# A change to a kernel

A Trainium2 kernel in raw Bass. Each change is traced through the code before it is run; then its result is given, and at the end why.

## The inputs

The reference program's inputs, by name, type and shape:

~~~text
x: float32 [6250, 128]
src: int32 [200000]
dst: int32 [200000]
edge_weight: float32 [200000]
L0_gnn_weight: float32 [3, 128, 128]
L0_gnn_w_ih: float32 [384, 128]
L0_gnn_w_hh: float32 [384, 128]
L0_gnn_b_ih: float32 [384]
L0_gnn_b_hh: float32 [384]
L1_gnn_W0: float32 [128, 128]
L1_gnn_b0: float32 [128]
L1_gnn_W1: float32 [128, 128]
L1_gnn_b1: float32 [128]
L1_gnn_W2: float32 [128, 128]
L1_gnn_b2: float32 [128]
~~~

## The kernel

This version passes the check below. Parts that the changes do not touch are left out, as marked.

~~~python
from contextlib import ExitStack
import concourse.bass as bass
from concourse import mybir
F32 = mybir.dt.float32
I32 = mybir.dt.int32
F16 = mybir.dt.float16
BF16 = mybir.dt.bfloat16
ALU = mybir.AluOpType
ACT = mybir.ActivationFunctionType
P = 128
N_NODES = 6250
N_EDGES = 200000
N_LAYERS = 3
EPS = 1e-5
NORM_BOUND = 12.0
TINY = 2.0 ** -100
EXPONENT = 0x7F800000
MAGNITUDE = 0x7FFFFFFF
ONE_EXP = 1 << 23
BIAS = 127
HALF_TOP = 14
TILES = -(-N_NODES // P)
NODES = TILES * P
FULL = N_NODES // P
TAIL = N_NODES - FULL * P
GROUPS = 14
GW = NODES // GROUPS
SUB = GW // 4
PARTS = GW // SUB
STRIPS = NODES // SUB
SLABS = 7
SH = TILES // SLABS
ROW = TILES * SUB
SIZE = STRIPS * P * ROW
WIN = 2
SLOTS = P
SHARE = SLOTS // WIN
LANES = 112
GATHERS = NODES // WIN // LANES
WINDOWS = GATHERS * LANES
FOREIGN = P
PREPS = 4
PG = GATHERS // PREPS
BATCH = 8
BUFS = 4
WPARTS = 3
STRIP_BATCHES = SUB // WIN // BATCH
STRIPS_PER_GATHER = WIN * LANES // SUB
BATCHES_PER_GATHER = STRIPS_PER_GATHER * STRIP_BATCHES
EB = 125
BLOCKS = N_EDGES // EB
CHUNK = 4
CHUNKS = [(c, min(CHUNK, TILES - c)) for c in range(0, TILES, CHUNK)]
NC = len(CHUNKS)
def gnn_program(nc, x, src, dst, firsts, edge_weight, gnn_w, w_ih, w_hh, b_ih, b_hh,
                W0, b0, W1, b1, W2, b2, out):
    ctx = ExitStack()
    with ctx:
        def sb(name, shape, dt=F32):
            return ctx.enter_context(nc.sbuf_tensor(name, shape, dt))
        def sem(name):
            return ctx.enter_context(nc.semaphore(name))
        adj_w = nc.dram_tensor("adj_w", [SIZE + P], F32).ap()
        adj_c = nc.dram_tensor("adj_c", [SIZE + P], F32).ap()
        adj_h = nc.dram_tensor("adj_h", [SIZE], F16).ap()
        def strip_rows(adj):
            return adj[0:SIZE].rearrange("(u p e) -> u p e", p=P, e=ROW)
        def strips(adj):
            return adj[0:SIZE].rearrange("(u p h c) -> p u h c", p=P, h=TILES, c=SUB)
        xT = sb("xT", [P, NODES])
        shared = sb("shared", [P, NODES + 6 * GW])
        KINDS = 2 + WIN
        transposed = shared[:, 0:KINDS * LANES].rearrange("p (k w) -> p k w", k=KINDS)
        columns = shared[:, KINDS * LANES:KINDS * LANES + (2 + WPARTS * WIN) * LANES].bitcast(BF16)\
            .rearrange("p (b k w) -> p b k w", b=2, k=2 + WPARTS * WIN)
        resT = shared[:, 0:NODES]
        def gate_buffer(i):
            return shared[:, NODES + i * GW:NODES + (i + 1) * GW]
        Y = sb("Y", [P, TILES, P])
# ... lines 80 to 102 left out
        unscale = sb("unscale", [P, 1], I32)
        bases = sb("bases", [LANES, GATHERS])
        n_blocks = sb("n_blocks", [LANES, GATHERS])
        in_block = sb("in_block", [LANES, GATHERS])
        block_i = sb("block_i", [LANES, GATHERS], I32)
        starts = sb("starts", [LANES, GATHERS])
        starts_i = sb("starts_i", [LANES, GATHERS], I32)
        below = sb("below", [LANES, WIN + 1, GATHERS])
        places = sb("places", [LANES, WIN, GATHERS])
        degrees = sb("degrees", [LANES, WIN, GATHERS])
        take = sb("take", [LANES, WIN, GATHERS + 2])
        take_i = sb("take_i", [LANES, WIN, GATHERS + 2], I32)
        take_now = sb("take_now", [LANES, WIN], I32)
        slot_lo = sb("slot_lo", [LANES, WIN, GATHERS + 1])
        slot_hi = sb("slot_hi", [LANES, WIN, GATHERS + 1])
        disorder = sb("disorder", [LANES, PREPS])
        covered = sb("covered", [LANES, 2])
# ... lines 120 to 144 left out
        ps = ctx.enter_context(nc.psum_tensor("ps", [P, 8, 512], F32))
# ... lines 146 to 157 left out
        s_setv = sem("s_setv")
# ... lines 159 to 171 left out
        s_var = sem("s_var")
        s_std = sem("s_std")
        s_rec = sem("s_rec")
        s_spread = sem("s_spread")
        s_norm = sem("s_norm")
        s_res = sem("s_res")
        s_outp = sem("s_outp")
        s_outa = sem("s_outa")
        s_sc = sem("s_sc")
        s_bnd = sem("s_bnd")
        s_yh = sem("s_yh")
        s_mark = sem("s_mark")
        s_tops = sem("s_tops")
        s_out = sem("s_out")
        s_first = sem("s_first")
        s_pv = sem("s_pv")
        s_rows = [sem(f"s_rows{c}") for c in range(PREPS)]
        s_wdst = [sem(f"s_wdst{c}") for c in range(PREPS)]
        s_take = sem("s_take")
        s_wsrc = sem("s_wsrc")
        s_wwgt = sem("s_wwgt")
        s_key = sem("s_key")
        s_cov = sem("s_cov")
        s_flag = sem("s_flag")
        s_colp = sem("s_colp")
        s_cola = sem("s_cola")
        s_colv = sem("s_colv")
        s_hot = sem("s_hot")
        s_zero_hot = sem("s_zero_hot")
        s_hotw = sem("s_hotw")
        s_bmm = sem("s_bmm")
        s_bev = sem("s_bev")
        s_strip = [sem("s_strip0"), sem("s_strip1")]
        s_sfree = sem("s_sfree")
        s_built = sem("s_built")
        s_mark_dve = sem("s_mark_dve")
        s_mark_pool = sem("s_mark_pool")
        s_mark_pe = sem("s_mark_pe")
        GV = 5
        BV = 19
        N_IN = 17
        N_CONST = 20
        AHEAD = 2
        KEY_STEPS = 7
        COL_STEPS = 2 * WPARTS
        KEYS_AT = 2
        SOURCES_AT = 4
        TRANSPOSE_AT = 5
        WEIGHTS_AT = 10
        COLUMNS_AT = 12
        BLOCK_STEPS, START_STEPS, DEGREE_STEPS = PG + 2, 4, 9
        order = [("block", 0)]
        for c in range(1, PREPS):
            order += [("block", c), ("start", c - 1)] + ([("degree", c - 2)] if c > 1 else [])
        order += [("start", PREPS - 1), ("degree", PREPS - 2), ("degree", PREPS - 1)]
        BLOCKS_READY, STARTS_READY, steps = {}, {}, 1
        for kind, c in order:
            steps += {"block": BLOCK_STEPS, "start": START_STEPS, "degree": DEGREE_STEPS}[kind]
            if kind != "degree":
                (BLOCKS_READY if kind == "block" else STARTS_READY)[c] = steps
        PREP_ALL = steps + 9
        START = 1
        FREE = 2
        SC = 9
        SET0 = 1
        SET_ALL = SET0 + NC + 3 + 1
        ring_flat = ring[:, :, :, :, :].rearrange("p s u h c -> p (s u h c)")
        def prep(i, dt=F32, width=GATHERS * SLOTS):
            v = ring_flat[0:LANES, i * GATHERS * SLOTS:i * GATHERS * SLOTS + width]
            return v if dt == F32 else v.bitcast(dt)
        def by_window(v, width=SLOTS):
            return v.rearrange("p (g e) -> p g e", e=width)
        strip_w = ring_flat[:, 0:2 * ROW].rearrange("p (b h c) -> p b h c", b=2, h=TILES)
        strip_h = ring_flat[:, 2 * ROW:3 * ROW].bitcast(F16).rearrange("p (b h c) -> p b h c", b=2, h=TILES)
        y_flat = Y[:, :, :].rearrange("p t f -> p (t f)")
        def buffer_of(par, k):
            return (par * BATCHES_PER_GATHER + k) % BUFS
        def hots(start, width):
            return y_flat[:, start:start + BUFS * BATCH * width // 2].bitcast(BF16)\
                .rearrange("p (b x w) -> p b x w", b=BUFS, w=BATCH)
        hot_lo = hots(0, P)
        after_lo = BUFS * BATCH * P // 2
        hot_key = hots(after_lo, TILES)
        after_key = after_lo + BUFS * BATCH * TILES // 2
        hot_weight = ring_flat[:, 3 * ROW:3 * ROW + BUFS * BATCH * WPARTS * WIN * TILES // 2].bitcast(BF16)\
            .rearrange("p (b x w) -> p b x w", b=BUFS, w=BATCH)
        def weigh(engine, par, k, first, n):
            lanes, cols = slice(k * BATCH, (k + 1) * BATCH), slice(first * WIN, (first + n) * WIN)
            buf = buffer_of(par, k)
            key = hot_key[:, buf, :, :].rearrange("p (o x) w -> p o x w", o=1)
            weight = columns[:, par, 2 + cols.start:2 + cols.stop, lanes].rearrange("p c (o w) -> p c o w", o=1)
            out = hot_weight[:, buf, cols.start * TILES:cols.stop * TILES, :].rearrange("p (c x) w -> p c x w", x=TILES)
            return engine.tensor_tensor(out, key.to_broadcast([P, n * WIN, TILES, BATCH]),
                                        weight.to_broadcast([P, n * WIN, TILES, BATCH]), ALU.mult)
        def stage(i, dt=F32):
            v = y_flat[0:LANES, after_key + i * SLOTS:after_key + (i + 1) * SLOTS]
            return v if dt == F32 else v.bitcast(dt)
        src_now, key_now, lo_now, int_now, from_lo, to_hi = range(6)
        weights_now = (6, 7)
        COLUMN_BANK = 4 * ((TRANSPOSE_AT + 1) % 2)
        ring_h = ring_flat[:, 0:SLABS * GW * SH // 2].bitcast(F16).rearrange(
# ... lines 273 to 276 left out
        def group(t, g):
            return t[:, bass.ds(g * GW, GW)]
        def tile_cols(t, n=1):
            return slice(t * P, (t + n) * P)
        block = ctx.enter_context(nc.Block())
        @block.sync
        def _(sp):
# ... lines 284 to 295 left out
            with sp.If(fits):
                with sp.Fori(0, GATHERS) as t:
                    for b in range(STRIPS_PER_GATHER):
                        u = STRIPS_PER_GATHER * t + b
# ... lines 300 to 304 left out
                        sp.wait_ge(s_strip[b], 32 * (t + 1))
                        sp.sem_inc(s_sfree, 1)
            with sp.Else():
                sp.wait_ge(s_zfill, 1)
# ... lines 309 to 312 left out
                with sp.Fori(0, BLOCKS) as b:
# ... lines 314 to 316 left out
                    for k, (t, a) in enumerate(cols):
                        sp.dma_start(t[:, :], a[edges].rearrange("(p o) -> p o", o=1)).then_inc(s_ld[k], 16)
                    for k, (t, a) in enumerate(((src_r, src), (dst_r, dst), (w_r, edge_weight))):
                        sp.dma_start(t[:, :], a[edges].rearrange("(o e) -> o e", o=1).to_broadcast([EB, EB]))\
                          .then_inc(s_ld[2 + k], 16)
                sp.wait_ge(s_scattered, START + BLOCKS)
            sp.sem_inc(s_built, 1)
            def stream(adj, dest, first):
                with sp.Fori(0, N_LAYERS) as l:
                    with sp.Fori(0, GROUPS) as g:
                        n = (first + l) * GROUPS + g
                        for s in range(SLABS):
                            sp.wait_ge(s_used, SLABS * n + s + 1)
                            sp.dma_start(dest[:, s, :, :, :],
                                         strips(adj)[:, bass.ds(PARTS * g, PARTS), s * SH:(s + 1) * SH, :])\
                              .then_inc(s_slab[s], 16)
# ... lines 333 to 346 left out
        def _(pool):
# ... lines 348 to 363 left out
            pool.memset(x_tops[:, :], NORM_BOUND).then_inc(s_const, 1)
            pool.iota(bases[:, :], pattern=[[WIN * LANES, GATHERS]], base=0, channel_multiplier=WIN,
                      allow_small_or_imprecise_dtypes=True).then_inc(s_const, 1)
            pool.iota(iota_lo[:, :, :], pattern=[[1, P], [0, BATCH]], base=0, channel_multiplier=0,
                      allow_small_or_imprecise_dtypes=True).then_inc(s_const, 1)
            pool.iota(iota_key[:, :, :], pattern=[[1, TILES], [0, BATCH]], base=-FOREIGN, channel_multiplier=0,
                      allow_small_or_imprecise_dtypes=True).then_inc(s_const, 1)
            pool.iota(slot_iota[:, :], pattern=[[1, SHARE]], base=0, channel_multiplier=0,
                      allow_small_or_imprecise_dtypes=True).then_inc(s_const, 1)
            pool.memset(ones[:, :], 1.0).then_inc(s_const, 1)
            pool.memset(take[:, :, :], 0.0).then_inc(s_const, 1)
            pool.memset(slot_lo[:, :, :], 0.0).then_inc(s_const, 1)
            pool.memset(slot_hi[:, :, :], 0.0).then_inc(s_const, 1)
            rows = by_window(prep(3, I32, GATHERS * EB), EB)
            def gather_blocks(c):
                pool.wait_ge(s_pv, BLOCKS_READY[c])
                for g in range(c * PG, (c + 1) * PG):
                    pool.indirect_dma_start(out=rows[:, g, :], out_offset=None, in_=dst.rearrange("(b e) -> b e", e=EB),
                                            in_offset=bass.IndirectOffsetOnAxis(ap=block_i[:, g:g + 1], axis=0))\
                        .then_inc(s_rows[c], 16)
            def gather_destinations(c):
                pool.wait_ge(s_pv, STARTS_READY[c])
                for g in range(c * PG, (c + 1) * PG):
                    pool.indirect_dma_start(out=by_window(prep(1, I32))[:, g, :], out_offset=None,
                                            in_=dst.rearrange("(e o) -> e o", o=1),
                                            in_offset=bass.IndirectOffsetOnAxis(ap=starts_i[:, g:g + 1], axis=0))\
                        .then_inc(s_wdst[c], 16)
            gather_blocks(0)
            for c in range(1, PREPS):
                gather_blocks(c)
                gather_destinations(c - 1)
            gather_destinations(PREPS - 1)
            pool.wait_ge(s_flag, 1)
            fits = pool.value_load(flag[0:1, 0:1], min_val=0, max_val=1)
            with pool.If(fits):
                def gather(arr, dt, to, s):
                    for d in range(WIN):
                        pool.indirect_dma_start(out=stage(to[d], dt)[:, d * SHARE:(d + 1) * SHARE], out_offset=None,
                                                in_=arr.rearrange("(e o) -> e o", o=1),
                                                in_offset=bass.IndirectOffsetOnAxis(ap=take_now[:, d:d + 1], axis=0))\
                            .then_inc(s, 16)
                def gather_sources(t):
                    pool.tensor_copy(take_now[:, :].rearrange("p (d o) -> p d o", o=1), take_i[:, :, bass.ds(t, 1)])\
                        .then_inc(s_take, 1)
                    pool.wait_ge(s_take, t + 1)
                    pool.sem_inc(s_mark_pool, 1)
                    gather(src, I32, (src_now, src_now), s_wsrc)
                pool.wait_ge(s_pv, PREP_ALL)
                pool.wait_ge(s_setp, NC)
                pool.memset(stage(weights_now[0]), 0.0).then_inc(s_zero_hot, 1)
                pool.memset(stage(weights_now[1]), 0.0).then_inc(s_zero_hot, 1)
                pool.wait_ge(s_zero_hot, 2)
                gather_sources(0)
                gather(edge_weight, F32, weights_now, s_wwgt)
                pool.wait_ge(s_key, KEY_STEPS)
                pool.wait_ge(s_colp, 1)
                pool.wait_ge(s_wwgt, 16 * WIN)
                gather_sources(1)
                gather(edge_weight, F32, weights_now, s_wwgt)
                with pool.Fori(0, GATHERS // 2) as i:
                    for par in range(2):
                        t = 2 * i + par
                        pool.wait_ge(s_colv, COL_STEPS * (t + 1))
                        for k in range(BATCHES_PER_GATHER):
                            if k == SOURCES_AT:
                                pool.wait_ge(s_key, KEY_STEPS * (t + 2))
                                pool.wait_ge(s_wwgt, 16 * WIN * (t + 2))
                                pool.sem_inc(s_mark_pool, 1)
                                gather_sources(t + 2)
                            if k == WEIGHTS_AT:
                                pool.wait_ge(s_colp, t + 2)
                                pool.sem_inc(s_mark_pool, 1)
                                gather(edge_weight, F32, weights_now, s_wwgt)
            with pool.Else():
                pool.wait_ge(s_zero, 16 * 2 * STRIPS)
                with pool.Fori(0, BLOCKS) as b:
                    pool.wait_ge(s_bv, START + BV * (b + 1))
                    pool.sem_inc(s_mark_pool, 1)
                    for adj, val, s in ((adj_w, w_sum, s_scw), (adj_c, count, s_scc)):
                        pool.indirect_dma_start(out=adj.rearrange("(e o) -> e o", o=1),
                                                out_offset=bass.IndirectOffsetOnAxis(ap=cell[:, 0:1], axis=0),
                                                in_=val[:, :], in_offset=None, compute_op=ALU.add).then_inc(s, 16)
                    pool.wait_ge(s_scw, 16 * (b + 1))
                    pool.wait_ge(s_scc, 16 * (b + 1))
                    pool.sem_inc(s_scattered, 1)
        @block.tensor
        def _(pe):
            pe.sem_inc(s_used, SLABS)
            pe.sem_inc(s_evac, FREE)
            pe.sem_inc(s_gate, FREE)
            for s in (s_gv, s_rz, s_n, s_ye, s_bv, s_scattered):
                pe.sem_inc(s, START)
            pe.sem_inc(s_bmm, BUFS)
            pe.sem_inc(s_bev, 2 * 2)
            pe.sem_inc(s_sfree, AHEAD)
            pe.sem_inc(s_cent, AHEAD)
            pe.wait_ge(s_const, N_CONST)
            pe.wait_ge(s_in, 16 * N_IN)
            for j, (c, n) in enumerate(CHUNKS):
                if j >= 2:
                    pe.wait_ge(s_setv, SET0 + j - 1)
                for k in range(n):
                    mm = pe.transpose(ps[:, 6 + j % 2, k * P:(k + 1) * P], Y[:, c + k, :], ident[:, :])
                mm.then_inc(s_setp, 1)
            for j in range(9):
                mm = pe.transpose(ps[:, j // 4, (j % 4) * P:(j % 4 + 1) * P], w_raw[:, j, :], ident[:, :])
            mm.then_inc(s_setp, 1)
            def node_major(layer, w):
                for j, (c, n) in enumerate(CHUNKS):
                    pe.wait_ge(s_ye, START + NC * layer + max(j - 1, 0))
                    for k in range(n):
                        mm = pe.matmul(ps[:, 6 + j % 2, k * P:(k + 1) * P], xT[:, tile_cols(c + k)], w,
                                       start=True, stop=True)
                    mm.then_inc(s_yp, 1)
                pe.wait_ge(s_ye, START + NC * layer + NC)
                pe.sem_inc(s_mark_pe, 1)
            def aggregate(n, bank, last=True):
                pe.wait_ge(s_evac, n + 1)
                for s in range(SLABS):
                    pe.wait_ge(s_slab[s], 16 * (n + 1))
                    for k in range(SH):
                        h = s * SH + k
                        mm = pe.matmul(ps[:, bank, 0:GW], Y[:, h, :], ring[:, s, :, k, :],
                                       start=(h == 0), stop=(last and h == TILES - 1))
                    mm.then_inc(s_used, 1)
            def gates(n, par, g):
                xg = xT[:, bass.ds(g * GW, GW)]
                pe.wait_ge(s_evac, FREE + n + 1)
                pe.wait_ge(s_rz, START + 2 * n)
                pe.wait_ge(s_gv, START + GV * n)
                for bank, c in ((2, 0), (3, 1)):
                    pe.matmul(ps[:, bank, 0:GW], wT[:, c, :], aggS[par], start=True, stop=False)
                    pe.matmul(ps[:, bank, 0:GW], wT[:, 3 + c, :], xg, start=False, stop=True)
                pe.matmul(ps[:, 4, 0:GW], wT[:, 2, :], aggS[par], start=True, stop=True)
                pe.matmul(ps[:, 5, 0:GW], wT[:, 5, :], xg, start=True, stop=True).then_inc(s_gate, 1)
# ... lines 499 to 505 left out
            with pe.If(fits):
                def slots_to_partitions(t, bank):
                    pe.wait_ge(s_key, KEY_STEPS * (t + 1))
                    pe.wait_ge(s_wwgt, 16 * WIN * (t + 1))
                    for kind, v in enumerate((key_now, lo_now) + weights_now):
                        mm = pe.transpose(ps[:, bank, kind * LANES:(kind + 1) * LANES], stage(v), ident[0:LANES, 0:LANES])
                    mm.then_inc(s_colp, 1)
                slots_to_partitions(0, COLUMN_BANK)
                pe.wait_ge(s_cola, 1)
                with pe.Fori(0, GATHERS // 2) as i:
                    for par in range(2):
                        t = 2 * i + par
                        for k in range(BATCHES_PER_GATHER):
                            n = BATCHES_PER_GATHER * t + k
                            bank, buf = 4 * (k % 2), buffer_of(par, k)
                            pe.wait_ge(s_bev, 2 * (n + 1))
# ... lines 522 to 524 left out
                            if k == TRANSPOSE_AT + 1:
                                pe.wait_ge(s_cola, t + 2)
                            pe.wait_ge(s_hot, 3 * n + 3)
                            for w in range(BATCH):
# ... lines 529 to 532 left out
                            for w in range(BATCH):
                                sums = ps[:, bank + WIN + w // 4, w % 4 * WIN * TILES:(w % 4 + 1) * WIN * TILES]
                                for part in range(WPARTS):
                                    cols = slice(part * WIN * TILES, (part + 1) * WIN * TILES)
                                    mm = pe.matmul(sums, hot_lo[:, buf, :, w], hot_weight[:, buf, cols, w],
                                                   start=(part == 0), stop=(part == WPARTS - 1))
                            mm.then_inc(s_bmm, 1)
            pe.wait_ge(s_built, 1)
# ... lines 541 to 577 left out
            with pe.If(fits):
                with pe.Fori(0, N_LAYERS) as l:
# ... lines 580 to 593 left out
                    pe.wait_ge(s_ye, START + NC * layer + NC)
                    pe.sem_inc(s_mark_pe, 1)
                    with pe.Fori(0, GROUPS // 2) as i:
                        for par in range(2):
                            n = n0 + 2 * i + par
                            pe.wait_ge(s_evac, n + 1)
                            for s in range(SLABS):
                                pe.wait_ge(s_slab[s], 16 * (n + 1))
                                for k in range(SH):
                                    for part in (Y_high, Y_low):
                                        mm = pe.matmul(ps[:, par, 0:GW], part[:, s * SH + k, :], ring_h[:, s, :, k, :],
                                                       start=(s == 0 and k == 0 and part is Y_high), stop=False)
                                mm.then_inc(s_used, 1)
                            pe.matmul(ps[:, par, 0:GW], wcur[:, :], group(xT, 2 * i + par),
# ... lines 608 to 630 left out
        def _(act):
# ... lines 632 to 645 left out
            def evac(n, par):
                act.wait_ge(s_used, SLABS * (n + 2))
                act.wait_ge(s_gate, n + 1)
                act.activation(aggS[par], ps[:, par, 0:GW], ACT.Copy).then_inc(s_evac, 1)
            def update(n):
                act.wait_ge(s_gate, FREE + n + 1)
                act.wait_ge(s_gv, START + GV * n)
                act.activation(r_t, ps[:, 2, 0:GW], ACT.Sigmoid, bias=brz[:, 0:1]).then_inc(s_rz, 1)
                act.activation(z_t, ps[:, 3, 0:GW], ACT.Sigmoid, bias=brz[:, 1:2]).then_inc(s_rz, 1)
                act.wait_ge(s_gv, START + GV * n + 2)
                act.activation(n_t, t_t, ACT.Tanh).then_inc(s_n, 1)
            act.wait_ge(s_flag, 1)
            fits = act.value_load(flag[0:1, 0:1], min_val=0, max_val=1)
            with act.If(fits):
                def take_columns(t):
                    act.wait_ge(s_colp, t + 1)
                    act.activation(transposed,
                                   ps[:, COLUMN_BANK, 0:KINDS * LANES].rearrange("p (k w) -> p k w", k=KINDS), ACT.Copy)\
                       .then_inc(s_cola, 1)
                take_columns(0)
                with act.Fori(0, GATHERS // 2) as i:
                    for par in range(2):
                        t = 2 * i + par
                        for k in range(BATCHES_PER_GATHER):
                            if k == TRANSPOSE_AT:
                                act.wait_ge(s_colv, COL_STEPS * (t + 1))
                                take_columns(t + 1)
                            n = BATCHES_PER_GATHER * t + k
                            b, part = divmod(k, STRIP_BATCHES)
                            if part == 0:
                                act.wait_ge(s_sfree, STRIPS_PER_GATHER * t + b + 1)
                            act.wait_ge(s_bmm, BUFS + n + 1)
                            bank = 4 * (k % 2)
                            cols = slice(part * BATCH * WIN, (part + 1) * BATCH * WIN)
                            act.activation(strip_h[:, b, :, cols].rearrange("p h (w d) -> p d w h", d=WIN),
                                           ps[:, bank:bank + 2, 0:BATCH * TILES].rearrange("p d (w h) -> p d w h", h=TILES),
# ... lines 682 to 699 left out
            def layer_norm(which):
                with act.Fori(0, GROUPS) as g:
                    act.wait_ge(s_cent, AHEAD + which * GROUPS + g + 1)
                    act.activation(group(y_flat, g), group(xT, g), ACT.Square).then_inc(s_sq, 1)
                act.wait_ge(s_var, which + 1)
                act.activation(y_flat[:, 0:GW], ps[:, 2, 0:GW], ACT.Sqrt, bias=eps_t[:, 0:1]).then_inc(s_std, 1)
# ... lines 706 to 738 left out
        def _(dve):
            dve.memset(Y[:, FULL, :], 0.0).then_inc(s_setv, 1)
            dve.wait_ge(s_const, N_CONST)
            prepared = [0]
            def prep_step(ins):
                prepared[0] += 1
                ins.then_inc(s_pv, 1)
                dve.wait_ge(s_pv, prepared[0])
            dve.wait_ge(s_first, 16)
            firsts_f = prep(5, F32, BLOCKS)
            prep_step(dve.tensor_copy(firsts_f, prep(4, I32, BLOCKS)))
            rows = by_window(prep(3, I32, GATHERS * EB), EB)
            def base_of(part, width):
                return bases[:, part].rearrange("p (g o) -> p g o", o=1).to_broadcast([LANES, PG, width])
            def prepare_block(c, part):
                for g in range(c * PG, (c + 1) * PG):
                    prep_step(dve.tensor_scalar(prep(0, F32, BLOCKS), firsts_f, bases[:, g:g + 1], 0.0, ALU.is_lt,
                                                ALU.add, accum_out=n_blocks[:, g:g + 1]))
                prep_step(dve.tensor_scalar(n_blocks[:, part], n_blocks[:, part], -1.0, 0.0, ALU.add, ALU.max))
                prep_step(dve.tensor_copy(block_i[:, part], n_blocks[:, part]))
            def prepare_start(c, part):
                dve.wait_ge(s_rows[c], 16 * PG)
                less = by_window(prep(4, F32, PG * EB), EB)
                prep_step(dve.tensor_tensor(less, rows[:, part, :], base_of(part, EB), ALU.is_lt))
                prep_step(dve.tensor_reduce(in_block[:, part], less, mybir.AxisListType.X, ALU.add))
                prep_step(dve.scalar_tensor_tensor(out=starts[:, part], in0=n_blocks[:, part], scalar=float(EB),
                                                   in1=in_block[:, part], op0=ALU.mult, op1=ALU.add))
                prep_step(dve.tensor_scalar(starts_i[:, part], starts[:, part], float(N_EDGES - SLOTS), None, ALU.min))
            def prepare_degree(c, part):
                dve.wait_ge(s_wdst[c], 16 * PG)
                rel, less = by_window(prep(2, F32, PG * SLOTS)), by_window(prep(4, F32, PG * SLOTS))
                prep_step(dve.tensor_tensor(rel, by_window(prep(1, I32))[:, part, :], base_of(part, SLOTS),
                                            ALU.subtract))
                for d in range(WIN + 1):
                    prep_step(dve.tensor_scalar(less, rel, float(d), None, ALU.is_lt))
                    prep_step(dve.tensor_reduce(below[:, d, part], less, mybir.AxisListType.X, ALU.add))
                falls = less[:, :, 0:SLOTS - 1]
                prep_step(dve.tensor_tensor(falls, rel[:, :, 0:SLOTS - 1], rel[:, :, 1:SLOTS], ALU.is_gt))
                prep_step(dve.tensor_scalar(falls, falls, 1.0, 0.0, ALU.mult, ALU.add, accum_out=disorder[:, c:c + 1]))
            for kind, c in order:
                part = slice(c * PG, (c + 1) * PG)
                {"block": prepare_block, "start": prepare_start, "degree": prepare_degree}[kind](c, part)
            real = slice(0, GATHERS)
            prep_step(dve.tensor_scalar(starts[:, :], starts[:, :], float(N_EDGES - SLOTS), None, ALU.min))
            prep_step(dve.tensor_tensor(places[:, :, :], below[:, 0:WIN, :],
                                        starts[:, :].rearrange("p (o g) -> p o g", o=1)
                                        .to_broadcast([LANES, WIN, GATHERS]), ALU.add))
            prep_step(dve.tensor_tensor(degrees[:, :, :], below[:, 1:WIN + 1, :], below[:, 0:WIN, :], ALU.subtract))
            prep_step(dve.tensor_scalar(take[:, :, real], places[:, :, :], float(N_EDGES - SHARE), None, ALU.min))
            prep_step(dve.tensor_copy(take_i[:, :, :], take[:, :, :]))
            prep_step(dve.tensor_tensor(slot_lo[:, :, real], places[:, :, :], take[:, :, real], ALU.subtract))
            prep_step(dve.tensor_tensor(slot_hi[:, :, real], slot_lo[:, :, real], degrees[:, :, :], ALU.add))
            prep_step(dve.tensor_scalar(degrees[:, :, :], degrees[:, :, :], float(SHARE), 0.0, ALU.min, ALU.add,
                                        accum_out=covered[:, 0:1]))
            prep_step(dve.tensor_scalar(disorder[:, :], disorder[:, :], float(-1), 0.0, ALU.mult, ALU.add,
                                        accum_out=covered[:, 1:2]))
            assert prepared[0] == PREP_ALL
            dve.wait_ge(s_cov, 1)
            dve.tensor_scalar(flag[:, :], ps[0:1, 4, 0:1], float(N_EDGES), None, ALU.is_equal).then_inc(s_flag, 1)
            dve.wait_ge(s_flag, 1)
            dve.wait_ge(s_setp, NC + 1)
            dve.tensor_tensor(brz[:, :], bih[:, 0:2], bhh[:, 0:2], ALU.add).then_inc(s_setv, 1)
            fits = dve.value_load(flag[0:1, 0:1], min_val=0, max_val=1)
            with dve.If(fits):
                def by_share(v):
                    return v.rearrange("p (d e) -> p d e", e=SHARE)
                def make_keys(t):
                    made = [0]
                    def key_step(ins):
                        made[0] += 1
                        ins.then_inc(s_key, 1)
                        dve.wait_ge(s_key, KEY_STEPS * t + made[0])
                    def edge_of(bounds):
                        return bounds[:, :, bass.ds(t, 1)].to_broadcast([LANES, WIN, SHARE])
                    slot = slot_iota[:, :].rearrange("p (o e) -> p o e", o=1).to_broadcast([LANES, WIN, SHARE])
                    key_step(dve.tensor_tensor(by_share(stage(from_lo)), slot, edge_of(slot_lo), ALU.is_ge))
                    key_step(dve.tensor_tensor(by_share(stage(to_hi)), slot, edge_of(slot_hi), ALU.is_lt))
                    key_step(dve.tensor_tensor(stage(to_hi), stage(to_hi), stage(from_lo), ALU.mult))
                    dve.wait_ge(s_wsrc, 16 * WIN * (t + 1))
                    key_step(dve.tensor_scalar(stage(int_now, I32), stage(src_now, I32), 7, None,
                                               ALU.logical_shift_right))
                    key_step(dve.scalar_tensor_tensor(out=stage(key_now), in0=stage(to_hi), scalar=float(-FOREIGN),
                                                      in1=stage(int_now, I32), op0=ALU.mult, op1=ALU.add))
                    key_step(dve.tensor_scalar(stage(int_now, I32), stage(src_now, I32), P - 1, None, ALU.bitwise_and))
                    key_step(dve.tensor_copy(stage(lo_now), stage(int_now, I32)))
                    assert made[0] == KEY_STEPS
                def make_columns(t, par):
                    made = [0]
                    def col_step(ins):
                        made[0] += 1
                        ins.then_inc(s_colv, 1)
                        dve.wait_ge(s_colv, COL_STEPS * t + made[0])
                    dve.wait_ge(s_cola, t + 1)
                    rest = transposed[:, 2:KINDS, :]
                    col_step(dve.tensor_copy(columns[:, par, 0:2, :], transposed[:, 0:2, :]))
                    for p in range(WPARTS):
                        part = columns[:, par, 2 + p * WIN:2 + (p + 1) * WIN, :]
                        col_step(dve.tensor_copy(part, rest))
                        if p < WPARTS - 1:
                            col_step(dve.tensor_tensor(rest, rest, part, ALU.subtract))
                    assert made[0] == COL_STEPS
                make_keys(0)
                make_columns(0, 0)
                with dve.Fori(0, GATHERS // 2) as i:
                    for par in range(2):
                        t = 2 * i + par
                        for k in range(BATCHES_PER_GATHER):
                            if k == KEYS_AT:
                                dve.wait_ge(s_colp, t + 1)
                                make_keys(t + 1)
                            if k == COLUMNS_AT:
                                make_columns(t + 1, 1 - par)
                            n = BATCHES_PER_GATHER * t + k
                            dve.wait_ge(s_bmm, n + 1)
                            for hot, iota, kind in ((hot_key, iota_key, 0), (hot_lo, iota_lo, 1)):
                                values = columns[:, par, kind, k * BATCH:(k + 1) * BATCH]\
                                    .rearrange("p (o w) -> p o w", o=1).to_broadcast(list(iota.shape))
                                dve.tensor_tensor(hot[:, buffer_of(par, k), :, :], iota[:, :, :], values, ALU.is_equal)\
                                   .then_inc(s_hot, 1)
                            dve.wait_ge(s_hot, 3 * n + 1)
                            weigh(dve, par, k, 0, WPARTS).then_inc(s_hot, 1)
                dve.wait_ge(s_wsrc, 16 * WIN * (GATHERS + 2))
                dve.wait_ge(s_wwgt, 16 * WIN * (GATHERS + 2))
            with dve.Else():
                dve.memset(ring_flat[:, 0:ROW], 0.0).then_inc(s_zfill, 1)
                with dve.Fori(0, BLOCKS) as b:
                    for s in s_ld:
                        dve.wait_ge(s, 16 * (b + 1))
                    dve.wait_ge(s_scattered, START + b)
                    done = [0]
                    def step(ins):
                        done[0] += 1
                        ins.then_inc(s_bv, 1)
                        if done[0] < BV:
                            dve.wait_ge(s_bv, START + BV * b + done[0])
                    strip, major, minor, col, rep, keep, m1, m2 = (scal[:, i:i + 1] for i in range(8))
                    step(dve.tensor_scalar(same[:, :], src_r[:, :], src_c[:, 0:1], None, ALU.is_equal))
                    step(dve.scalar_tensor_tensor(out=both[:, :], in0=dst_r[:, :], scalar=dst_c[:, 0:1], in1=same[:, :],
                                                  op0=ALU.is_equal, op1=ALU.mult))
                    for other, acc in ((w_r, w_sum), (both, count), (earlier, n_before)):
                        step(dve.tensor_tensor_reduce(junk[:, :], both[:, :], other[:, :], 1.0, 0.0, ALU.mult, ALU.add,
                                                      acc[:, :]))
                    step(dve.tensor_scalar(lo_i[:, :], src_c[:, :], P - 1, None, ALU.bitwise_and))
                    step(dve.tensor_scalar(hi_i[:, :], src_c[:, :], 7, None, ALU.logical_shift_right))
                    step(dve.tensor_scalar(m1, dst_c[:, :], 1.0, None, ALU.mult))
                    step(dve.tensor_scalar(tjunk[:, :], thresholds[:, :], m1, 0.0, ALU.is_le, ALU.add,
                                           accum_out=strip))
                    step(dve.scalar_tensor_tensor(out=major, in0=strip, scalar=float(P), in1=lo_i[:, :],
                                                  op0=ALU.mult, op1=ALU.add))
                    step(dve.scalar_tensor_tensor(out=col, in0=strip, scalar=float(-SUB), in1=dst_c[:, :],
                                                  op0=ALU.mult, op1=ALU.add))
                    step(dve.scalar_tensor_tensor(out=minor, in0=hi_i[:, :], scalar=float(SUB), in1=col,
                                                  op0=ALU.mult, op1=ALU.add))
                    step(dve.tensor_scalar(rep, n_before[:, :], 0.0, None, ALU.is_gt))
                    step(dve.tensor_scalar(keep, n_before[:, :], 0.0, None, ALU.is_equal))
                    step(dve.tensor_scalar(m1, major, float(ROW), keep, ALU.mult, ALU.mult))
                    step(dve.scalar_tensor_tensor(out=part_i[:, 0:1], in0=rep, scalar=float(SIZE), in1=m1,
                                                  op0=ALU.mult, op1=ALU.add))
                    step(dve.tensor_scalar(m2, minor, keep, None, ALU.mult))
                    step(dve.scalar_tensor_tensor(out=part_i[:, 1:2], in0=rep, scalar=row_id[:, 0:1], in1=m2,
                                                  op0=ALU.mult, op1=ALU.add))
                    dve.sem_inc(s_mark_dve, 1)
                    step(dve.tensor_tensor(cell[:, :], part_i[:, 0:1], part_i[:, 1:2], ALU.add))
                    assert done[0] == BV
            dve.wait_ge(s_built, 1)
            dve.wait_ge(s_setv, SET_ALL)
            dve.tensor_copy(resT, xT[:, :]).then_inc(s_setv, 1)
            dve.wait_ge(s_setv, SET_ALL + 1)
            def take_node_major(layer):
                for j, (c, n) in enumerate(CHUNKS):
                    dve.wait_ge(s_yp, NC * layer + j + 1)
                    dve.tensor_copy(Y[:, c:c + n, :], ps[:, 6 + j % 2, 0:n * P].rearrange("p (c f) -> p c f", f=P))\
                       .then_inc(s_ye, 1)
            with dve.Fori(0, N_LAYERS) as l:
                take_node_major(l)
                with dve.Fori(0, GROUPS) as g:
# ... lines 915 to 924 left out
                    dve.wait_ge(s_n, START + n + 1)
                    dve.tensor_tensor(xg, xg, n_t, ALU.subtract).then_inc(s_gv, 1)
                    dve.wait_ge(s_gv, START + GV * n + 3)
                    dve.wait_ge(s_rz, START + 2 * n + 2)
# ... lines 929 to 931 left out
            def layer_norm(which):
                with dve.Fori(0, GROUPS) as g:
                    dve.tensor_tensor(group(xT, g), group(xT, g), group(resT, g), ALU.add).then_inc(s_sum, 1)
                with dve.Fori(0, GROUPS // 2) as i:
                    for par in range(2):
                        g = 2 * i + par
                        dve.wait_ge(s_mean, which * GROUPS + g + 1)
                        dve.tensor_tensor(group(xT, g), group(xT, g), ps[:, par, 0:GW], ALU.subtract)\
                           .then_inc(s_cent, 1)
                dve.wait_ge(s_std, which + 1)
# ... lines 942 to 947 left out
            with dve.If(fits):
                with dve.Fori(0, N_LAYERS) as l:
                    layer = N_LAYERS + l
                    dve.wait_ge(s_evac, FREE + layer * GROUPS)
                    scaled = [0]
                    def sc_step(ins, wait=True):
                        scaled[0] += 1
                        ins.then_inc(s_sc, 1)
                        if wait:
                            dve.wait_ge(s_sc, SC * l + scaled[0])
                    def one(t):
                        return t[:, bass.ds(2 * N_LAYERS + l, 1), :].rearrange("p o f -> p (o f)")
# ... lines 960 to 970 left out
                    sc_step(dve.tensor_copy(bcur[:, :], bg[:, bass.ds(l, 1)]), wait=False)
                    assert scaled[0] == SC
                    for j, (c, n) in enumerate(CHUNKS):
                        dve.wait_ge(s_yh, NC * l + j + 1)
                        dve.tensor_tensor(Y_low[:, c:c + n, :],
                                          ps[:, 4 + j % 4, 0:n * P].rearrange("p (t f) -> p t f", f=P),
                                          Y_high[:, c:c + n, :], ALU.subtract).then_inc(s_ye, 1)
                    with dve.Fori(0, GROUPS) as g:
                        dve.wait_ge(s_evac, FREE + layer * GROUPS + g + 1)
                        dve.sem_inc(s_mark, 1)
                        dve.tensor_reduce(x_tops[:, bass.ds(g, 1)], group(xT, g), mybir.AxisListType.X, ALU.max)\
                           .then_inc(s_tops, 1)
# ... lines 983 to 992 left out
_INS = ['x', 'src', 'dst', 'firsts', 'edge_weight', 'L0_gnn_weight', 'L0_gnn_w_ih', 'L0_gnn_w_hh', 'L0_gnn_b_ih', 'L0_gnn_b_hh',
        'L1_gnn_W0', 'L1_gnn_b0', 'L1_gnn_W1', 'L1_gnn_b1', 'L1_gnn_W2', 'L1_gnn_b2']
def kernel(**inputs):
# ... lines 996 to 1002 left out
    for name in _INS:
        a = _np.ascontiguousarray(inputs[name])
        arrays[f"in_{name}"] = a
        args.append(nc.dram_tensor(f"in_{name}", a.shape, _mybir.dt.from_np(a.dtype), kind="ExternalInput").ap())
    args.append(nc.dram_tensor("out_0", (N_NODES, P), _mybir.dt.float32, kind="ExternalOutput").ap())
# ... lines 1008 to 1011 left out
~~~

## The check

Each version is built for the chip and then run in the instruction-level simulator with its race detector on. The run must end, and the outputs must be finite and agree with the reference within bounds. A version can fail by a data race, a semaphore race, a deadlock, NaN or inf, wrong values, a read of memory that it has not written, or a refusal by the build. The simulator fills memory that was never written with NaN and refuses most reads of bytes that still belong to an earlier tile.

## Change 1, to the kernel above

~~~diff
--- before.py
+++ after.py
@@ -215,10 +215,7 @@
         KEY_STEPS = 7
         COL_STEPS = 2 * WPARTS
         KEYS_AT = 2
-        SOURCES_AT = 4
         TRANSPOSE_AT = 5
-        WEIGHTS_AT = 10
-        COLUMNS_AT = 12
         BLOCK_STEPS, START_STEPS, DEGREE_STEPS = PG + 2, 4, 9
         order = [("block", 0)]
         for c in range(1, PREPS):
@@ -408,6 +405,23 @@
                     pool.wait_ge(s_take, t + 1)
                     pool.sem_inc(s_mark_pool, 1)
                     gather(src, I32, (src_now, src_now), s_wsrc)
+                def make_columns(t, par):
+                    made = [0]
+                    def col_step(ins):
+                        made[0] += 1
+                        ins.then_inc(s_colv, 1)
+                        pool.wait_ge(s_colv, COL_STEPS * t + made[0])
+                        pool.sem_inc(s_mark_pool, 1)
+                    pool.wait_ge(s_cola, t + 1)
+                    pool.sem_inc(s_mark_pool, 1)
+                    rest = transposed[:, 2:KINDS, :]
+                    col_step(pool.tensor_copy(columns[:, par, 0:2, :], transposed[:, 0:2, :]))
+                    for p in range(WPARTS):
+                        part = columns[:, par, 2 + p * WIN:2 + (p + 1) * WIN, :]
+                        col_step(pool.tensor_copy(part, rest))
+                        if p < WPARTS - 1:
+                            col_step(pool.tensor_tensor(rest, rest, part, ALU.subtract))
+                    assert made[0] == COL_STEPS
                 pool.wait_ge(s_pv, PREP_ALL)
                 pool.wait_ge(s_setp, NC)
                 pool.memset(stage(weights_now[0]), 0.0).then_inc(s_zero_hot, 1)
@@ -415,25 +429,23 @@
                 pool.wait_ge(s_zero_hot, 2)
                 gather_sources(0)
                 gather(edge_weight, F32, weights_now, s_wwgt)
+                pool.wait_ge(s_wwgt, 16 * WIN)
                 pool.wait_ge(s_key, KEY_STEPS)
+                gather_sources(1)
                 pool.wait_ge(s_colp, 1)
-                pool.wait_ge(s_wwgt, 16 * WIN)
-                gather_sources(1)
                 gather(edge_weight, F32, weights_now, s_wwgt)
+                make_columns(0, 0)
                 with pool.Fori(0, GATHERS // 2) as i:
                     for par in range(2):
                         t = 2 * i + par
-                        pool.wait_ge(s_colv, COL_STEPS * (t + 1))
-                        for k in range(BATCHES_PER_GATHER):
-                            if k == SOURCES_AT:
-                                pool.wait_ge(s_key, KEY_STEPS * (t + 2))
-                                pool.wait_ge(s_wwgt, 16 * WIN * (t + 2))
-                                pool.sem_inc(s_mark_pool, 1)
-                                gather_sources(t + 2)
-                            if k == WEIGHTS_AT:
-                                pool.wait_ge(s_colp, t + 2)
-                                pool.sem_inc(s_mark_pool, 1)
-                                gather(edge_weight, F32, weights_now, s_wwgt)
+                        pool.wait_ge(s_key, KEY_STEPS * (t + 2))
+                        pool.wait_ge(s_wwgt, 16 * WIN * (t + 2))
+                        pool.sem_inc(s_mark_pool, 1)
+                        gather_sources(t + 2)
+                        pool.wait_ge(s_colp, t + 2)
+                        pool.sem_inc(s_mark_pool, 1)
+                        gather(edge_weight, F32, weights_now, s_wwgt)
+                        make_columns(t + 1, 1 - par)
             with pool.Else():
                 pool.wait_ge(s_zero, 16 * 2 * STRIPS)
                 with pool.Fori(0, BLOCKS) as b:
@@ -822,32 +834,15 @@
                     key_step(dve.tensor_scalar(stage(int_now, I32), stage(src_now, I32), P - 1, None, ALU.bitwise_and))
                     key_step(dve.tensor_copy(stage(lo_now), stage(int_now, I32)))
                     assert made[0] == KEY_STEPS
-                def make_columns(t, par):
-                    made = [0]
-                    def col_step(ins):
-                        made[0] += 1
-                        ins.then_inc(s_colv, 1)
-                        dve.wait_ge(s_colv, COL_STEPS * t + made[0])
-                    dve.wait_ge(s_cola, t + 1)
-                    rest = transposed[:, 2:KINDS, :]
-                    col_step(dve.tensor_copy(columns[:, par, 0:2, :], transposed[:, 0:2, :]))
-                    for p in range(WPARTS):
-                        part = columns[:, par, 2 + p * WIN:2 + (p + 1) * WIN, :]
-                        col_step(dve.tensor_copy(part, rest))
-                        if p < WPARTS - 1:
-                            col_step(dve.tensor_tensor(rest, rest, part, ALU.subtract))
-                    assert made[0] == COL_STEPS
                 make_keys(0)
-                make_columns(0, 0)
                 with dve.Fori(0, GATHERS // 2) as i:
                     for par in range(2):
                         t = 2 * i + par
+                        dve.wait_ge(s_colv, COL_STEPS * (t + 1))
                         for k in range(BATCHES_PER_GATHER):
                             if k == KEYS_AT:
                                 dve.wait_ge(s_colp, t + 1)
                                 make_keys(t + 1)
-                            if k == COLUMNS_AT:
-                                make_columns(t + 1, 1 - par)
                             n = BATCHES_PER_GATHER * t + k
                             dve.wait_ge(s_bmm, n + 1)
                             for hot, iota, kind in ((hot_key, iota_key, 0), (hot_lo, iota_lo, 1)):
@@ -859,6 +854,7 @@
                             weigh(dve, par, k, 0, WPARTS).then_inc(s_hot, 1)
                 dve.wait_ge(s_wsrc, 16 * WIN * (GATHERS + 2))
                 dve.wait_ge(s_wwgt, 16 * WIN * (GATHERS + 2))
+                dve.wait_ge(s_colv, COL_STEPS * (GATHERS + 1))
             with dve.Else():
                 dve.memset(ring_flat[:, 0:ROW], 0.0).then_inc(s_zfill, 1)
                 with dve.Fori(0, BLOCKS) as b:
~~~

### Trace

1. The hunks, in order.
 - Constants: `SOURCES_AT`, `WEIGHTS_AT` and `COLUMNS_AT` go; `KEYS_AT` and `TRANSPOSE_AT` stay.
 - Pool gets `make_columns`, touching `transposed`, `columns`, `s_cola`, `s_colv` and `s_mark_pool`.
 - Pool prologue: `gather_sources(1)` moves ahead of `s_colp >= 1`, the `s_wwgt` wait moves to the front, and `make_columns(0, 0)` is added.
 - Pool loop: the `s_colv` wait and the `k` loop go; each trip ends in `make_columns(t + 1, 1 - par)`.
 - DVE loses both calls of `make_columns` and gains `wait_ge(s_colv, COL_STEPS * (t + 1))` per gather.
 - DVE gains a last wait `COL_STEPS * (GATHERS + 1)`.

2. Numbers. TILES = 49, NODES = 6272, GW = 448, SUB = 112, GATHERS = 28, STRIP_BATCHES = 7, BATCHES_PER_GATHER = 14, COL_STEPS = 6, KEY_STEPS = 7. `s_wsrc` and `s_wwgt` rise by 32 per gather.

3. Removed names: does any printed line still use the three constants? The old Pool `k` loop and the DVE `COLUMNS_AT` test are both deleted, and no other printed use remains. The kernel is partly left out, so unseen lines are not judged.

4. Operand legality on Pool. `transposed` and `columns` are views of `shared`, which is SBUF; PSUM is read only by ACT in `take_columns`. The Trainium skill's GPSIMD page lists `tensor_copy` among Pool's operations and describes its `tensor_tensor`. `tensor_tensor(rest, rest, part, ALU.subtract)` has an fp32 input, a bf16 input and an fp32 output, and `tensor_copy(part, rest)` casts fp32 to bf16. The ordinary elementwise path computes in fp32. Shapes are [P, 2, 112] for `rest` and `part`, and equally for the key/lo copy. They match.

5. Pool to Pool inside `make_columns`. Copy writes `part`, subtract reads it, the next copy reads `rest`. The Trainium skill's GPSIMD page warns that consecutive Pool instructions are no barrier between cores. Each `col_step` has `.then_inc(s_colv, 1)` followed by a wait for `6t + made`. Trip t = 0 waits 1, 2, ... 6; t = 1 waits 7 ... 12. Step count: one copy, three part copies, two subtracts = 6, so the assertion holds.

6. Prologue. `gather_sources(0)` brings `s_wsrc` to 32; the weights gather brings `s_wwgt` to 32. Pool waits 32, then `s_key >= 7`. DVE's `make_keys(0)` waits for `s_wsrc >= 32` and gives 7. Does `gather_sources(1)` before `s_colp >= 1` overwrite something PE still reads? It writes `take_now` and `src_now`. The readers of `take_now` are the two gathers, finished by `s_wwgt >= 32` and by `s_wsrc >= 32` behind `s_key`. `src_now` is read by `make_keys(0)`, finished at 7. PE's `for kind, v in enumerate((key_now, lo_now) + weights_now)` omits `src_now`. The weight buffers are rewritten only after `pool.wait_ge(s_colp, 1)`. The move is ordered.

7. `make_columns(0, 0)`: Pool waits `s_cola >= 1`. ACT's `take_columns(0)` needs `s_colp >= 1`, and PE's transpose needs `s_key >= 7` and `s_wwgt >= 32`. All are met without Pool's new work, so `s_colv` reaches 6 and DVE enters gather 0.

8. Trip t = 0. DVE passes `s_colv >= 6`, runs k = 0 and 1, then at k = 2 has `s_colp >= 1` and runs `make_keys(1)` with `s_wsrc >= 64`, already issued. `s_key` becomes 14. Pool waits 14 and `s_wwgt >= 64`, copies `take_i` column 2, and gathers sources to 96. It then waits `s_colp >= 2`. The PE call for t + 1 lies in the left-out lines before `if k == TRANSPOSE_AT + 1`; its needs, by the printed function, are `s_key >= 14` and `s_wwgt >= 64`, both met. ACT at k = 5 waits `s_colv >= 6` and takes columns 1, so `s_cola` = 2. Pool fills `columns[:, 1]` and `s_colv` becomes 12. DVE waits 12 at the start of gather 1.

9. Can a cycle form? For gather t + 1's columns, Pool needs DVE at k = 2, PE at its transpose, ACT at k = 5, all within gather t. PE at k = 6 waits `s_cola >= t + 2`, which ACT supplies from `s_colp` and `s_colv >= 6(t+1)`, already reached. None of these asks for `s_colv` of t + 1. DVE asks for it only after k = 13. No cycle.

10. Middle trip, t = 13, par = 1. Pool writes `columns[:, 0]` for gather 14. Its last readers are DVE's one-hots and `weigh` in gather 12. Is DVE done with them? In gather 12 the last batch has n = 14·12 + 13 = 181, and PE waits `s_hot >= 3·181 + 3` = 546, all of DVE's increments so far. PE's `s_colp` for gather 14 follows PE's work on gather 12, and Pool waits `s_colp >= 15` before writing. This is a semaphore chain, not reliance on DVE issue order. The write after read closes there.

11. `transposed`. ACT overwrites it for t + 1 after `s_colv >= 6(t+1)`, which includes Pool's last copy out of `rest`. Pool reads only after `s_cola >= t + 2`. Both directions are ordered. DVE no longer touches it until the end.

12. Read after write on `columns`: DVE waits for the full 6(t+1), and every increment comes from Pool, each held by the previous wait. Could Pool run past 6(t+1) while DVE or ACT still awaits it? Pool's next step needs `s_key >= 7(t+2)`, which DVE produces after its `s_colv` wait, and `s_cola >= t + 2`, which ACT produces after its own. So each wait sees one definite set of increments.

13. Other semaphores. `s_key >= 7(t+2)`: DVE's next increment comes in gather t + 1, behind `s_colv >= 6(t+2)`, which Pool supplies after this wait. `s_wwgt` passes 32(t+2) only after `s_colp >= t + 2`, hence after PE's wait on it. `s_wsrc` likewise passes 32(t+2) only after `s_key >= 7(t+2)`. `s_take` waits t + 3 after the copy for column t + 2. `s_mark_pool` has no printed waiter.

14. In-loop reuse of `take_now`: the copy for t + 2 follows `s_wwgt >= 32(t+2)`, so the weights gather for t + 1 has read its offsets. The sources gather has finished too, by `s_key`. The weights gather for t + 2 uses the same column.

15. Last trip, t = 27. Pool awaits `s_key >= 203`, made by `make_keys(28)`; it gathers column 29 of 30 and awaits `s_colp >= 29` and `s_cola >= 29`. It raises `s_colv` to 6·29 = 174. DVE's last waits are `s_wsrc` and `s_wwgt >= 960` = 32·30, and `s_colv >= 174`. All match.

16. After the branch, `dve.tensor_copy(resT, xT[:, :])` overwrites `shared[:, 0:6272]`, which covers `transposed` (0 to 448) and `columns` (448 to 1344). Pool's last reads and writes could be late now that another engine makes them. The added `dve.wait_ge(s_colv, COL_STEPS * (GATHERS + 1))` orders them, and through `s_cola` also ACT's last write.

17. Values. Key and lo values are small integers within about ±128, exact in bf16. The weight split is the same chain of cast and residual, so the sum of three parts is kept.

18. Weighing. No printed line breaks order, count or legality. The riskiest new access is Pool's write of `columns[:, 1 - par]` against DVE's reads of gather t - 1, closed by `pool.wait_ge(s_colp, t + 2)` through PE's `s_hot` waits; next is the `resT` overwrite, closed by step 16. Residual doubt lies in the left-out PE lines and the mixed-dtype Pool operation. The forecast is a pass.

Verdict before the run: it passes the check (chance of passing: 88 in 100).

### Result

The version passed the check.

## Why change 1 passed

A near version failed with a data race:

~~~text
RaceCondition: Single-core race (core 0)
WRITE(shared) without proper synchronization with prior op READ(shared) which is Pool instruction #402, but this WRITE is only synchronized with Pool instructions through #397.
Prior Instruction I-906 :  PL TensorCopy out=[dt.bfloat16@shared_set+896:[[17920, 128], [1, 224]]] in=[dt.float32@shared_set:[[8960, 128], [1, 224]]]  update:S[s_colv]++1
Current Instruction I-5201 : DVE TensorCopy wait:S[s_setv]>=18 out=[dt.float32@shared_set:[[8960, 128], [1, 6272]]] in=[dt.float32@xT_set:[[6272, 128], [1, 6272]]]  update:S[s_setv]++1
~~~

From that version to this one:

~~~diff
--- before.py
+++ after.py
@@ -855,4 +855,5 @@
                 dve.wait_ge(s_wsrc, 16 * WIN * (GATHERS + 2))
                 dve.wait_ge(s_wwgt, 16 * WIN * (GATHERS + 2))
+                dve.wait_ge(s_colv, COL_STEPS * (GATHERS + 1))
             with dve.Else():
                 dve.memset(ring_flat[:, 0:ROW], 0.0).then_inc(s_zfill, 1)
~~~

`make_columns` now runs on Pool. Its last call, `make_columns(28, 0)`, serves a gather that no batch uses, so nothing else on DVE's path needs its result. After the branch `dve.tensor_copy(resT, xT[:, :])` overwrites columns 0 to 6272 of `shared`. These hold `transposed` (0 to 448) and `columns` (448 to 1344).

The other waits stop short of it. `s_wwgt` reaches 960 from a gather issued before that call, and the last loop wait on `s_colv` is 6·28 = 168. The added `dve.wait_ge(s_colv, COL_STEPS * (GATHERS + 1))` asks for 174, the last step of that call.

The near version lacks only this line. Its message pairs I-5201, the `resT` copy, with I-906, a Pool copy from `transposed` to bf16 offset 896, the start of `columns[:, 0]`. DVE was synchronized with Pool through #397, and the copy is #402. The trip is not named; it is likely the call for gather 28. The deciding rule comes from the message and the code: a write on one engine needs a semaphore path from another engine's earlier read. In the kernel before the change DVE made these columns itself, and each `col_step` waited on `s_colv`.

The trace in hindsight. The forecast was right. Step 16 decided it: it names the `resT` overwrite, the ranges 0 to 448 and 448 to 1344, and the added wait. Step 15 has the right final counts, 203, 960 and 174. Step 18 ranks the reuse of `columns` by gather parity first and the `resT` overwrite second; the near run shows that the second is the one that the added line guards. Steps 8 and 10 lean on PE's transpose call in left-out lines. The pass settles the doubts about those lines and about the mixed-dtype Pool operation for the simulator only; a chip is not run.

To carry over. When a pipelined step moves to another engine, check that its last, unused prefetch is waited for before the shared buffer gets a new use. The waits inside the loop may cover only the results that are consumed.
